# A change to a kernel

A Trainium2 kernel in raw Bass. Each change is traced through the code before it is run; then its result is given, and at the end why.

## The inputs

The reference program's inputs, by name, type and shape:

~~~text
x: float32 [32, 128, 128]
ctx_1024: float32 [32, 77, 128]
mask_1x1xSxS2_fk1: float32 [1, 1, 128, 77]
L0_attn_w_qkv: float32 [128, 3072]
L0_attn_w_gates: float32 [128, 16]
L0_attn_w_out: float32 [1024, 128]
L0_xattn_wq: float32 [128, 128]
L0_xattn_bq: float32 [128]
L0_xattn_wk: float32 [128, 128]
L0_xattn_bk: float32 [128]
L0_xattn_wv: float32 [128, 128]
L0_xattn_bv: float32 [128]
L0_xattn_wo: float32 [128, 128]
L0_xattn_bo: float32 [128]
L0_ffn_Wr: float32 [128, 8]
L0_ffn_W1: float32 [8, 128, 512]
L0_ffn_b1: float32 [8, 512]
L0_ffn_W2: float32 [8, 512, 128]
L0_ffn_b2: float32 [8, 128]
~~~

## The kernel

This version passes the check below. Parts that the changes do not touch are left out, as marked.

~~~python
from contextlib import ExitStack
import concourse.bass as bass
from concourse import mybir
ALU = mybir.AluOpType
ACT = mybir.ActivationFunctionType
AX = mybir.AxisListType
F32 = mybir.dt.float32
BF16 = mybir.dt.bfloat16
I32 = mybir.dt.int32
P = 128
B = 32
H, DH = 16, 64
INNER = H * DH
NCH = INNER // P
SOFTCAP = 50.0
S2 = 77
XD = P // H
NE, FF = 8, 512
NFC = FF // P
REGION = B * P + P
NT = 40
ROW = P + 4
PROB, TOKEN = P, P + 1
NOBODY = 8000.0
EPS = 1e-5
HEAD_W = DH + 1
def head_of(wave, k):
    return 8 * (wave // 2) + 2 * k + wave % 2
class Chain:
    def __init__(self, eng, sem, per):
        self.eng, self.sem, self.per = eng, sem, per
    def start(self, batch):
        self.base, self.k = batch * self.per, 0
    def link(self, ins):
        self.k += 1
        ins.then_inc(self.sem, 1)
        self.eng.wait_ge(self.sem, self.base + self.k)
    def end(self):
        assert self.k == self.per, (self.k, self.per)
def at_least(eng, sem, value):
    if not isinstance(value, int) or value > 0:
        eng.wait_ge(sem, value)
def has(n, low, high):
    return not isinstance(n, int) or low <= n <= high
def run_steps(eng, step, early=lambda: None):
    step(-1, 1)
    step(0, 0)
    step(0, 1)
    early()
    step(1, 0)
    step(1, 1)
    with eng.Fori(2, B // 2 - 1) as i:
        step(i, 0)
        step(i, 1)
    for i in (B // 2 - 1, B // 2):
        step(i, 0)
        step(i, 1)
def decoder_layer(nc, x, xT, ctxT, mask, w_qkv, w_gates, w_out, wq, bq, wk, bk, wv, bv, wo, bo,
                  Wr, W1, b1, W2, b2, out):
    out_rows = out.rearrange("b s d -> (b s) d")
    scratch = nc.dram_tensor("scratch", [NE * REGION + P, ROW], F32, kind="Internal").ap()
    with ExitStack() as ctx:
        def sb(name, shape, dt=F32):
            return ctx.enter_context(nc.sbuf_tensor(name, shape, dt))
        def sem(name):
            return ctx.enter_context(nc.semaphore(name))
        ps = ctx.enter_context(nc.psum_tensor("ps", [P, 8, 512], F32))
# ... lines 68 to 72 left out
        bv_sb, bo_sb = sb("bv_sb", [S2, P]), sb("bo_sb", [P, P])
# ... lines 74 to 76 left out
        mask_sb = sb("mask_sb", [P, S2])
        ident = sb("ident", [P, P])
        before = sb("before", [P, P])
        ones = sb("ones", [P, P])
# ... lines 81 to 91 left out
        v1 = [sb(f"v1{u}", [P, H, HEAD_W]) for u in range(2)]
        probs = [sb(f"probs{g}", [P, 4, P]) for g in range(4)]
        gate_z, gate_e, gate_1, gate = (sb(f"gate_{s}", [P, H]) for s in ("z", "e", "1", "g"))
# ... lines 95 to 98 left out
        y1 = sb("y1", [P, P])
        y2 = sb("y2", [P, P])
        bn = sb("bn", [P, 2, 6])
        mv = sb("mv", [P, 2, 2])
        var_eps = sb("var_eps", [P, 2])
        rstd = sb("rstd", [P, 2])
        x1 = [sb(f"x1_{u}", [P, P]) for u in range(2)]
        x1_bo = sb("x1_bo", [P, P])
        x1T = sb("x1T", [P, P])
# ... lines 108 to 110 left out
        logits = sb("logits", [P, H, S2])
        lmax = sb("lmax", [P, H])
        xprobsT = sb("xprobsT", [S2, H, P])
        xrec = sb("xrec", [P, P])
        xattnT = sb("xattnT", [P, P])
        row = [sb(f"row{u}", [P, ROW]) for u in range(2)]
        x2T = sb("x2T", [P, P])
        r_max = sb("r_max", [P, 1])
        r_low = sb("r_low", [P, NE])
        r_exp = sb("r_exp", [P, NE])
        r_sum = sb("r_sum", [P, 1])
        r_key = sb("r_key", [P, NE])
        r_first = sb("r_first", [P, 1])
        one_hot = sb("one_hot", [P, NE])
        counted = sb("counted", [P, NE])
        r_pos = sb("r_pos", [P, NE])
# ... lines 127 to 163 left out
        proj_ready, qk_kept, v_kept = sem("proj_ready"), sem("qk_kept"), sem("v_kept")
# ... lines 165 to 169 left out
        gate_exp_done = sem("gate_exp_done")
        stats_done, rstd_done = sem("stats_done"), sem("rstd_done")
        x1_done, x1_bo_done, x2_done = sem("x1_done"), sem("x1_bo_done"), sem("x2_done")
        x1T_ready, x1T_kept = sem("x1T_ready"), sem("x1T_kept")
        qkv1_ready, qkv1_kept = sem("qkv1_ready"), sem("qkv1_kept")
        xscores_ready, xscores_kept = sem("xscores_ready"), sem("xscores_kept")
        shifted, xexp_done = sem("shifted"), sem("xexp_done")
        xpT_ready, xpT_kept = sem("xpT_ready"), sem("xpT_kept")
        xav_ready, xattnT_kept = sem("xav_ready"), sem("xattnT_kept")
        y2_ready, y2_kept = sem("y2_ready"), sem("y2_kept")
        x2T_ready, x2T_kept = sem("x2T_ready"), sem("x2T_kept")
        router_ready, router_kept, r_exp_done = sem("router_ready"), sem("router_kept"), sem("r_exp_done")
        one_hot_done, place_ready, place_kept = sem("one_hot_done"), sem("place_ready"), sem("place_kept")
        row_done = sem("row_done")
        scattered = [sem(f"scattered{u}") for u in range(2)]
        dve_s, dve_x, dve_r, dve_t = sem("dve_s"), sem("dve_x"), sem("dve_r"), sem("dve_t")
# ... lines 186 to 198 left out
        N_FIRST, N_OTHER, N_FFN = 3, 10, 2
        N_POOL_CONST = 26
# ... lines 201 to 203 left out
        def _(sp):
            def load_batch(i, u):
                b = 2 * i + u
                if not (isinstance(b, int) and b < 2):
                    at_least(sp, y_ready, b - 1)
                sp.dma_start(xT_sb[u][:], xT[:, bass.ds(b * P, P)]).then_inc(xT_loaded[u], 16)
                at_least(sp, qkv1_ready, b - 1)
                sp.dma_start(ctx_sb[u][:], ctxT[:, bass.ds(b * S2, S2)]).then_inc(ctx_loaded[u], 16)
                if not (isinstance(b, int) and b < 2):
                    at_least(sp, y_kept, b)
                sp.dma_start(x_sb[u][:], x[bass.ds(b * P, P), :]).then_inc(x_loaded[u], 16)
            sp.dma_start(wqkv_sb[:], w_qkv).then_inc(first_w, 16)
            sp.dma_start(xT_sb[0][:], xT[:, 0:P]).then_inc(xT_loaded[0], 16)
            sp.dma_start(wg_sb[:], w_gates).then_inc(first_w, 16)
            sp.dma_start(wout_sb[:], w_out.rearrange("(c p) d -> p c d", p=P)).then_inc(first_w, 16)
            sp.dma_start(xT_sb[1][:], xT[:, P:2 * P]).then_inc(xT_loaded[1], 16)
            for u in range(2):
                sp.dma_start(ctx_sb[u][:], ctxT[:, u * S2:(u + 1) * S2]).then_inc(ctx_loaded[u], 16)
                sp.dma_start(x_sb[u][:], x[u * P:(u + 1) * P, :]).then_inc(x_loaded[u], 16)
            for dst, src in ((wq_sb, wq), (wk_sb, wk), (wv_sb, wv), (wo_sb, wo), (bq_sb, bq), (bk_sb, bk),
                             (wr_sb, Wr), (mask_sb, mask)):
                sp.dma_start(dst[:], src).then_inc(other_w, 16)
            sp.dma_start(bv_sb[:], bv.partition_broadcast(S2)).then_inc(other_w, 16)
            sp.dma_start(bo_sb[:], bo.partition_broadcast(P)).then_inc(other_w, 16)
            sp.dma_start(b_in[0][:], b1.rearrange("e (q f) -> (e q) f", q=P // NE)).then_inc(b_loaded, 16)
            sp.dma_start(b_in[1][:], b2.rearrange("e (q f) -> (e q) f", q=P // NE)).then_inc(b_loaded, 16)
            sp.dma_start(w1_sb[:, :].rearrange("p (e f) -> p e f", e=NE),
                         W1.rearrange("e d f -> d e f")).then_inc(ffn_w, 16)
            sp.dma_start(w2_sb[:, :].rearrange("p (e c d) -> p e c d", e=NE, c=NFC),
                         W2.rearrange("e (c p) d -> p e c d", p=P)).then_inc(ffn_w, 16)
            with sp.Fori(1, B // 2) as i:
                load_batch(i, 0)
                load_batch(i, 1)
            sp.wait_ge(b_split, 1)
            for w, dst in enumerate((b1_3, b2_3)):
                for k in range(3):
                    sp.dma_start(dst[k:k + 1, :], b_part[w][k][:]).then_inc(b_placed, 16)
            sp.wait_ge(table_done, 2)
            sp.wait_ge(tails_written, 16 * (NE + 1))
            sp.wait_ge(scattered[0], 16 * (B // 2))
            sp.wait_ge(scattered[1], 16 * (B // 2))
            def load_tile(jj, k):
                start = sp.value_load(row_at[0:1, bass.ds(4 * jj + k, 1)], min_val=0, max_val=NE * REGION)
                at_least(sp, stats3_done, 4 * jj + k - 3)
                sp.dma_start(trow[k][:], scratch[bass.ds(start, P), :]).then_inc(trow_loaded[k], 16)
            for k in range(4):
                load_tile(0, k)
            with sp.Fori(1, NT // 4) as jj:
                for k in range(4):
                    load_tile(jj, k)
            for k in range(4):
                sp.wait_ge(out_written[k], 16 * (NT // 4))
        @block.gpsimd
        def _(pool):
            def select(out_ap, in_ap, pattern, op, base=0, cm=0, fill=0.0):
                return pool.affine_select(out=out_ap, in_=in_ap, pattern=pattern, compare_op=op,
                                          fill=fill, base=base, channel_multiplier=cm)
            count = [0]
            def const(ins):
                ins.then_inc(pool_const, 1)
                count[0] += 1
            def settle():
                pool.wait_ge(pool_const, count[0])
# ... lines 267 to 297 left out
            pool.dma_start(scratch[NE * REGION:NE * REGION + P, :], nobody_row[:]).then_inc(tails_written, 16)
            def take_wait():
                pool.sem_inc(pool_passed, 1)
            def step(i, u):
                n = 2 * i + u
                m, r = n - 1, n - 2
                def causal(g):
                    at_least(pool, exp_done, 4 * n + g + 1)
                    take_wait()
                    select(probs[g][:], probs[g][:], [[0, 4], [1, P]], ALU.is_ge, cm=-1).then_inc(causal_done, 1)
                if has(n, 0, B - 1):
                    causal(0)
                    causal(1)
                if has(n, 2, B + 1):
                    at_least(pool, row_done, r + 1)
                    take_wait()
                    pool.indirect_dma_start(scratch[0:NE * REGION, :], bass.IndirectOffsetOnAxis(pos_i[u][:, 0:1], 0),
                                            row[u][:], None).then_inc(scattered[u], 16)
                if has(n, 0, B - 1):
                    causal(2)
                    causal(3)
                if has(n, 0, B):
                    a, z = (0 if has(n, 0, B - 1) else 1), (2 if has(n, 1, B) else 1)
                    at_least(pool, stats_done, 2 * n + 1 if has(n, 0, B - 1) else 2 * B)
                    take_wait()
                    pool.tensor_scalar(var_eps[:, a:z], mv[:, a:z, 1], EPS, None, ALU.add).then_inc(pool_ln, 1)
                    pool.wait_ge(pool_ln, n + 1)
                    take_wait()
                    pool.tensor_tensor(rstd[:, a:z], var_eps[:, a:z], half_neg[:, a:z], ALU.pow).then_inc(rstd_done, 1)
                if has(n, 0, B - 1):
                    at_least(pool, x1_done, n + 1)
                    take_wait()
                    pool.tensor_tensor(x1_bo[:], x1[u][:], bo_sb[:], ALU.add).then_inc(x1_bo_done, 1)
            pool.wait_ge(other_w, 16 * N_OTHER)
            run_steps(pool, step)
            pool.wait_ge(tail_done, 1)
            for e in range(NE):
                pool.indirect_dma_start(scratch[0:NE * REGION, :], bass.IndirectOffsetOnAxis(tail_i[:, e:e + 1], 0),
                                        nobody_row[:], None).then_inc(tails_written, 16)
            def tile(jj, k):
                j = 4 * jj + k
                pool.wait_ge(stats3_done, j + 1)
                take_wait()
                pool.tensor_scalar(var3[:], mv3[k % 2][:, 1:2], EPS, None, ALU.add).then_inc(pool_3, 1)
                pool.wait_ge(pool_3, j + 1)
                take_wait()
                pool.tensor_tensor(rstd3[k % 2][:], var3[:], half_neg[:, 0:1], ALU.pow).then_inc(rstd3_done, 1)
                pool.wait_ge(x3_done, j + 1)
                take_wait()
                pool.indirect_dma_start(out_rows, bass.IndirectOffsetOnAxis(tok_i[k][:, 0:1], 0), x3[k][:], None,
                                        bounds_check=B * P - 1, oob_is_err=False).then_inc(out_written[k], 16)
            with pool.Fori(0, NT // 4) as jj:
                for k in range(4):
                    tile(jj, k)
        @block.scalar
        def _(act):
            def step(i, u):
                n = 2 * i + u
                m, r = n - 1, n - 2
                def capped(g):
                    at_least(act, scores_ready, 4 * n + g + 1)
                    nc.scalar.activation(probs[g][:], ps[:, g % 2, :].rearrange("p (h i) -> p h i", h=4), ACT.Tanh,
                                         scale=1.0 / (DH ** 0.5 * SOFTCAP)).then_inc(tanh_done, 1)
                def exped(g):
                    act.wait_ge(tanh_done, 4 * n + g + 1)
                    nc.scalar.activation(probs[g][:], probs[g][:], ACT.Exp, scale=SOFTCAP).then_inc(exp_done, 1)
                if has(n, 0, B - 1):
                    capped(0)
                    capped(1)
                    exped(0)
                    exped(1)
                    at_least(act, y_kept, n + 1)
                    nc.scalar.activation(gate_e[:], gate_z[:], ACT.Exp, scale=-1.0).then_inc(gate_exp_done, 1)
                if has(n, 2, B + 1):
                    at_least(act, one_hot_done, r + 1)
                    nc.scalar.activation(r_exp[:], r_low[:], ACT.Exp, accum_out=r_sum[:]).then_inc(r_exp_done, 1)
                if has(n, 0, B - 1):
                    capped(2)
                    capped(3)
                    exped(2)
                    exped(3)
                if has(n, 1, B):
                    at_least(act, shifted, m + 1)
                    nc.scalar.activation(logits[:], logits[:], ACT.Exp).then_inc(xexp_done, 1)
                if has(n, -1, B - 2):
                    at_least(act, proj_ready, 6 * (n + 1) + 5)
                    nc.scalar.copy(v1[1 - u][:, 0:H // 2, 0:DH],
                                   ps[:, 6, :].rearrange("p (h d) -> p h d", d=DH)).then_inc(v_kept, 1)
                if has(n, 1, B):
                    for g in range(4):
                        at_least(act, xpT_ready, 4 * m + g + 1)
                        nc.scalar.copy(xprobsT[:, 4 * g:4 * g + 4, :],
                                       ps[0:S2, 2 + g, :].rearrange("p (h i) -> p h i", h=4)).then_inc(xpT_kept, 1)
                if has(n, -1, B - 2):
                    at_least(act, proj_ready, 6 * (n + 1) + 6)
                    nc.scalar.copy(v1[1 - u][:, H // 2:H, 0:DH],
                                   ps[:, 7, :].rearrange("p (h d) -> p h d", d=DH)).then_inc(v_kept, 1)
            act.wait_ge(pool_const, N_POOL_CONST)
            run_steps(act, step)
            def gelu(j, k):
                act.wait_ge(hid_ready, j + 1)
                nc.scalar.activation(hid[k % 2][:], ps[:, 2 + k % 2, :], ACT.Gelu).then_inc(gelu_done, 1)
            def keep_hidT(j, k):
                act.wait_ge(hidT_ready, j + 1)
                nc.scalar.copy(hidT[k % 2][:], ps[:, 4 + k % 2, :].rearrange("p (c i) -> p c i", c=NFC)).then_inc(
                    hidT_kept, 1)
            gelu(0, 0)
            with act.Fori(0, NT // 4 - 1) as jj:
                for k in range(4):
                    keep_hidT(4 * jj + k, k)
                    gelu(4 * jj + k + 1, k + 1)
            for j in range(NT - 4, NT):
                keep_hidT(j, j)
                if j + 1 < NT:
                    gelu(j + 1, j + 1)
        @block.vector
        def _(dve):
            S, X, R = Chain(dve, dve_s, 8), Chain(dve, dve_x, 3), Chain(dve, dve_r, 9)
            T = Chain(dve, dve_t, 10 + 14)
            def step(i, u):
                n = 2 * i + u
# ... lines 419 to 422 left out
                R.start(r)
                def keep_qk(j):
                    if has_p:
                        at_least(dve, proj_ready, 6 * (n + 1) + j + 1)
                        bank, dst = (2, 3, 6, 7)[j], (qT, kT)[j // 2][1 - u]
                        dve.tensor_copy(dst[:, 4 * (j % 2):4 * (j % 2) + 4, :],
                                        ps[:, bank, :].rearrange("p (c t) -> p c t", c=4)).then_inc(qk_kept, 1)
                def normalise(half):
                    at_least(dve, av_ready, 2 * n + half + 1)
                    both = ps[:, 0:2, 0:4 * HEAD_W].rearrange("p g (k d) -> p g k d", d=HEAD_W)
                    g = gate[:, 8 * half:8 * half + 8].rearrange("p (k g) -> p g k", g=2)
                    S.link(dve.reciprocal(rsum[:], both[:, :, :, DH]))
                    S.link(dve.tensor_tensor(rgate[:], rsum[:], g, ALU.mult))
                    dst = attn[:, 512 * half:512 * half + 512].rearrange("p (k g d) -> p g k d", g=2, d=DH)
                    dve.tensor_tensor(dst, both[:, :, :, 0:DH],
                                      rgate[:].unsqueeze(3).broadcast_to([P, 2, 4, DH]),
                                      ALU.mult).then_inc(attn_kept, 1)
                if has_r:
                    at_least(dve, x2T_ready, r + 1)
                    dve.tensor_copy(x2T[:], ps[:, 4, 0:P]).then_inc(x2T_kept, 1)
                if has_x:
                    at_least(dve, x1T_ready, m + 1)
                    dve.tensor_copy(x1T[:], ps[:, 6, 0:P]).then_inc(x1T_kept, 1)
                keep_qk(0)
                if has_r:
                    at_least(dve, router_ready, r + 1)
                    lg = ps[:, 5, 0:NE]
# ... lines 450 to 453 left out
                    dve.tensor_scalar(one_hot[:], falling[:], r_first[:, 0:1], None,
                                      ALU.is_equal).then_inc(one_hot_done, 1)
                if has_x:
                    at_least(dve, qkv1_ready, m + 1)
# ... lines 458 to 461 left out
                    dve.tensor_tensor(v_diag, ps[0:S2, 7, 2 * P:3 * P].rearrange("p (c h d) -> p c h d", c=4, h=4),
                                      bv_sb[:, :].rearrange("p (c h d) -> p c h d", c=4, h=4),
                                      ALU.add).then_inc(qkv1_kept, 1)
                keep_qk(1)
                if has_r:
                    at_least(dve, place_ready, r + 1)
                    R.link(dve.tensor_tensor(r_pos[:], ps[:, 4, P:P + NE], one_hot[:], ALU.mult))
                    R.link(dve.tensor_tensor(counted[:], counted[:], one_hot[:], ALU.add))
                    R.link(dve.tensor_reduce(pos_f[:], r_pos[:], AX.X, ALU.add))
                    R.link(dve.tensor_copy(pos_i[u][:], pos_f[:]))
                    R.link(dve.tensor_scalar(row[u][:, TOKEN:TOKEN + 1], row[u][:, TOKEN:TOKEN + 1], 2.0 * P, None,
                                             ALU.add))
                    dve.wait_ge(r_exp_done, r + 1)
                    dve.reciprocal(row[u][:, PROB:PROB + 1], r_sum[:]).then_inc(row_done, 1)
                keep_qk(2)
                if has_x:
                    for g in range(4):
                        at_least(dve, xscores_ready, 4 * m + g + 1)
                        dve.scalar_tensor_tensor(logits[:, 4 * g:4 * g + 4, :],
                                                 ps[:, 2 + g, 0:4 * S2].rearrange("p (h k) -> p h k", h=4),
                                                 XD ** -0.5, mask_sb[:].unsqueeze(1).broadcast_to([P, 4, S2]),
                                                 ALU.mult, ALU.add).then_inc(xscores_kept, 1)
                    dve.wait_ge(xscores_kept, 4 * m + 4)
                    X.link(dve.tensor_reduce(lmax[:], logits[:], AX.X, ALU.max))
                    dve.tensor_tensor(logits[:], logits[:], lmax[:].unsqueeze(2).broadcast_to([P, H, S2]),
                                      ALU.subtract).then_inc(shifted, 1)
                if has_s:
                    at_least(dve, gate_exp_done, n + 1)
                    S.link(dve.tensor_scalar(gate_1[:], gate_e[:], 1.0, None, ALU.add))
                    S.link(dve.reciprocal(gate[:], gate_1[:]))
                    normalise(0)
                keep_qk(3)
                if has_s:
                    normalise(1)
                    for k in range(2):
# ... lines 497 to 499 left out
                if has_x:
                    at_least(dve, xav_ready, m + 1)
                    X.link(dve.reciprocal(xrec[:], ps[:, 6, P:2 * P]))
                    dve.tensor_tensor(xattnT[:], ps[:, 6, 0:P], xrec[:], ALU.mult).then_inc(xattnT_kept, 1)
                if has(n, -1, B - 1):
                    at_least(dve, y_ready, n + 2)
# ... lines 506 to 512 left out
                if has_s:
                    S.link(dve.bn_stats(bn[:, 0, :], y1[:]))
                    dve.sem_inc(dve_passed, 1)
                    dve.bn_aggr(mv[:, 0, :], bn[:, 0, :]).then_inc(stats_done, 1)
                    S.end()
                if has_x:
                    at_least(dve, y2_ready, m + 1)
                    dve.wait_ge(x1_bo_done, m + 1)
                    dve.tensor_tensor(y2[:], ps[:, 7, 0:P], x1_bo[:], ALU.add).then_inc(y2_kept, 1)
                    dve.wait_ge(y2_kept, m + 1)
                    X.link(dve.bn_stats(bn[:, 1, :], y2[:]))
                    dve.sem_inc(dve_passed, 1)
                    dve.bn_aggr(mv[:, 1, :], bn[:, 1, :]).then_inc(stats_done, 1)
                    X.end()
                if has(n, 0, B):
                    at_least(dve, rstd_done, n + 1)
                if has_s:
                    dve.tensor_scalar(x1[u][:], y1[:], mv[:, 0, 0:1], rstd[:, 0:1], ALU.subtract,
                                      ALU.mult).then_inc(x1_done, 1)
                if has_x:
                    at_least(dve, scattered[1 - u], 16 * (i - 1 + u))
                    dve.tensor_scalar(row[1 - u][:, 0:P], y2[:], mv[:, 1, 0:1], rstd[:, 1:2], ALU.subtract,
                                      ALU.mult).then_inc(x2_done, 1)
                if has_r:
                    R.end()
            def split_biases():
                dve.wait_ge(b_loaded, 32)
                for w in range(2):
                    T.link(dve.tensor_copy(b_part[w][0][:], b_in[w][:]))
                    T.link(dve.tensor_tensor(b_rest[w][:], b_in[w][:], b_part[w][0][:], ALU.subtract))
                    T.link(dve.tensor_copy(b_part[w][1][:], b_rest[w][:]))
                    T.link(dve.tensor_tensor(b_rest[w][:], b_rest[w][:], b_part[w][1][:], ALU.subtract))
                    T.link(dve.tensor_copy(b_part[w][2][:], b_rest[w][:]))
                dve.memset(ones_3[:], 1.0).then_inc(b_split, 1)
            v_diag = bass.AP(v_exp[:].tensor, v_exp[:].offset, [list(v_exp[:].ap[0]), [P, 4], [32 + XD, 4], [1, XD]])
            dve.wait_ge(pool_const, N_POOL_CONST)
            dve.tensor_reduce(in_group[:], head_rows[:, :].rearrange("p (g k) -> p k g", g=4), AX.X,
                              ALU.add).then_inc(dve_const, 1)
            dve.wait_ge(other_w, 16 * N_OTHER)
            dve.tensor_scalar(mask_sb[:], mask_sb[:], -1.0e9, None, ALU.mult).then_inc(dve_const, 1)
            dve.wait_ge(dve_const, 2)
            T.start(0)
# ... lines 555 to 564 left out
            def over_tiles(t):
                return t[0:1, :].unsqueeze(1).broadcast_to([1, NT + 1, NE])
# ... lines 567 to 576 left out
            def keep_xeT(j, k):
                dve.wait_ge(xeT_ready, j + 1)
                dve.tensor_copy(xeT[k % 2][:], ps[:, k % 2, 0:P]).then_inc(xeT_kept, 1)
            def residual(j, k, jj):
                dve.wait_ge(y3_ready, j + 1)
                at_least(dve, x3_done, j - 1)
                dve.scalar_tensor_tensor(y3[k % 2][:], ps[:, 6 + k % 2, 0:P], trow[k][:, PROB:PROB + 1],
                                         trow[k][:, 0:P], ALU.mult, ALU.add).then_inc(y3_kept, 1)
                at_least(dve, out_written[k], 16 * jj)
                dve.tensor_copy(tok_i[k][:], trow[k][:, TOKEN:TOKEN + 1])
                dve.wait_ge(y3_kept, j + 1)
                dve.bn_stats(bn3[:], y3[k % 2][:]).then_inc(dve_3, 1)
                dve.wait_ge(dve_3, j + 1)
                dve.sem_inc(dve_passed, 1)
                dve.bn_aggr(mv3[k % 2][:], bn3[:]).then_inc(stats3_done, 1)
            def norm3(j, k):
                dve.wait_ge(rstd3_done, j + 1)
                dve.tensor_scalar(x3[k][:], y3[k % 2][:], mv3[k % 2][:, 0:1], rstd3[k % 2][:, 0:1], ALU.subtract,
                                  ALU.mult).then_inc(x3_done, 1)
# ... lines 596 to 615 left out
        def _(pe):
            mm, tr = pe.matmul, pe.transpose
            def step(i, u):
                n = 2 * i + u
                m, r = n - 1, n - 2
                has_s, has_x, has_r, has_p = (has(n, 0, B - 1), has(n, 1, B), has(n, 2, B + 1), has(n, -1, B - 2))
                def scores(g):
                    if g == 0:
                        at_least(pe, qk_kept, 4 * (n + 1))
                        at_least(pe, attnT_kept, 2 * n)
                    else:
                        at_least(pe, tanh_done, 4 * n + 2)
                    for k in range(4):
                        for w in range(2):
                            h = head_of(g + w, k)
                            rows = slice(DH * (h % 2), DH * (h % 2) + DH)
                            last = mm(ps[:, w, k * P:(k + 1) * P], kT[u][rows, h // 2, :], qT[u][rows, h // 2, :],
                                      start=True, stop=True)
                            if k == 3:
                                last.then_inc(scores_ready, 1)
                def project(j):
                    if not has_p:
                        return
                    bank = (2, 3, 6, 7, 6, 7)[j]
                    xt = xT_sb[1 - u]
                    if j == 0:
                        pe.wait_ge(xT_loaded[1 - u], 16 * (i + u + 1))
                        at_least(pe, y_kept, n + 1)
                    elif j == 1:
                        at_least(pe, xpT_kept, 4 * (n - 2) + 2)
                    elif j == 4:
                        at_least(pe, qk_kept, 4 * (n + 1) + 3)
                    elif j == 5:
                        at_least(pe, qk_kept, 4 * (n + 1) + 4)
                    if j < 4:
                        for c in range(4):
                            e = (j // 2) * INNER + (4 * (j % 2) + c) * P
                            last = mm(ps[:, bank, c * P:(c + 1) * P], wqkv_sb[:, e:e + P], xt[:], start=True, stop=True)
                    else:
                        e = 2 * INNER + 512 * (j - 4)
                        last = mm(ps[:, bank, :], xt[:], wqkv_sb[:, e:e + 512], start=True, stop=True)
                    last.then_inc(proj_ready, 1)
                def weigh(half):
                    if half == 0:
                        at_least(pe, tanh_done, 4 * n + 4)
                        at_least(pe, v_kept, 2 * (n + 1))
                    else:
                        at_least(pe, attn_kept, 2 * n + 1)
                    for w in range(2):
                        g = 2 * half + w
                        at_least(pe, causal_done, 4 * n + g + 1)
                        for k in range(4):
                            last = mm(ps[:, w, k * HEAD_W:(k + 1) * HEAD_W], probs[g][:, k, :],
                                      v1[u][:, head_of(g, k), :], start=True, stop=True)
                    last.then_inc(av_ready, 1)
                if has_s:
                    if isinstance(n, int) and n < 2:
                        pe.wait_ge(v_kept, 2 * (n + 1))
                    scores(0)
                if has_r:
                    at_least(pe, xpT_kept, 4 * (n - 2) + 3)
                    at_least(pe, x2_done, r + 1)
                    tr(ps[:, 4, 0:P], row[u][:, 0:P], ident[:]).then_inc(x2T_ready, 1)
                if has_x:
                    at_least(pe, xattnT_kept, n - 1)
                    at_least(pe, x1_done, m + 1)
                    tr(ps[:, 6, 0:P], x1[1 - u][:], ident[:]).then_inc(x1T_ready, 1)
                project(0)
                if has_r:
                    at_least(pe, x2T_kept, r + 1)
                    at_least(pe, xpT_kept, 4 * (n - 1))
                    mm(ps[:, 5, 0:NE], x2T[:], wr_sb[:], start=True, stop=True).then_inc(router_ready, 1)
                if has_s:
                    scores(2)
                if has_x:
                    at_least(pe, y2_kept, n - 1)
                    at_least(pe, x1T_kept, m + 1)
                    at_least(pe, ctx_loaded[1 - u], 16 * (i + u))
                    mm(ps[:, 7, 0:P], wq_sb[:], x1T[:], start=True, stop=True)
                    mm(ps[:, 7, P:P + S2], wk_sb[:], ctx_sb[1 - u][:], start=True, stop=True)
                    mm(ps[0:S2, 7, 2 * P:3 * P], ctx_sb[1 - u][:], wv_sb[:], start=True,
                       stop=True).then_inc(qkv1_ready, 1)
                project(1)
                if has_r:
                    at_least(pe, one_hot_done, r + 1)
                    mm(ps[:, 4, P:P + NE], before[:], one_hot[:], start=True, stop=False)
                    mm(ps[:, 4, P:P + NE], ones[:], counted[:], start=False, stop=True).then_inc(place_ready, 1)
                project(2)
                if has_x:
                    at_least(pe, qkv1_kept, m + 1)
                    for g in range(4):
                        if has_p and g < 2:
                            at_least(pe, qk_kept, 4 * (n + 1) + g + 1)
                        elif g == 0:
                            at_least(pe, y_kept, min(n + 1, B + 1))
                        elif g == 1:
                            at_least(pe, xpT_kept, 4 * (n - 2) + 2)
                        elif g == 2 and has_r:
                            at_least(pe, row_done, r + 1)
                        elif g == 3 and has_r:
                            at_least(pe, one_hot_done, r + 1)
                        rows = slice(32 * g, 32 * g + 32)
                        mm(ps[:, 2 + g, 0:4 * S2], q1T[rows, :], k_exp[rows, :, :].rearrange("p h k -> p (h k)"),
                           start=True, stop=True).then_inc(xscores_ready, 1)
                if has_s:
                    weigh(0)
                project(3)
                project(4)
                if has_s:
                    weigh(1)
                if has_x:
                    at_least(pe, xexp_done, m + 1)
                    for g in range(4):
                        at_least(pe, xscores_kept, 4 * m + g + 1)
                        for k in range(4):
                            last = tr(ps[0:S2, 2 + g, k * P:(k + 1) * P], logits[:, 4 * g + k, :], ident[:])
                        last.then_inc(xpT_ready, 1)
                project(5)
                if has_s:
                    at_least(pe, attn_kept, 2 * n + 2)
                    for w in range(2):
                        for c in range(4):
                            last = tr(ps[:, w, c * P:(c + 1) * P], attn[:, (4 * w + c) * P:(4 * w + c + 1) * P],
                                      ident[:])
                        last.then_inc(attnT_ready, 1)
                if has_x:
                    at_least(pe, xpT_kept, 4 * m + 4)
                    if has_p:
                        at_least(pe, v_kept, 2 * (n + 1) + 1)
                    for what, col in ((None, 0), (ones_exp, P)):
                        for k in range(4):
                            for c in range(4):
                                lhsT = v_exp[:, 4 * c + k, :] if what is None else what[:, k, :]
                                last = mm(ps[32 * c:32 * c + 32, 6, col:col + P], lhsT, xprobsT[:, 4 * c + k, :],
                                          start=(k == 0), stop=(k == 3))
                    last.then_inc(xav_ready, 1)
                if has(n, -1, B - 1):
                    if isinstance(n, int) and n < 0:
# ... lines 754 to 773 left out
            def T(j, k, jj):
                pe.wait_ge(trow_loaded[k], 16 * (jj + 1))
                at_least(pe, xeT_kept, j - 1)
                tr(ps[:, k % 2, 0:P], trow[k][:, 0:P], ident[:]).then_inc(xeT_ready, 1)
            def hidden(j, k, e):
                pe.wait_ge(xeT_kept, j + 1)
                at_least(pe, gelu_done, j - 1)
                mm(ps[:, 2 + k % 2, :], ones_3[:], b1_3[:, bass.ds(e * FF, FF)], start=True, stop=False)
                mm(ps[:, 2 + k % 2, :], xeT[k % 2][:], w1_sb[:, bass.ds(e * FF, FF)], start=False,
                   stop=True).then_inc(hid_ready, 1)
            def hidden_T(j, k):
                pe.wait_ge(gelu_done, j + 1)
                at_least(pe, hidT_kept, j - 1)
                for c in range(NFC):
                    last = tr(ps[:, 4 + k % 2, c * P:(c + 1) * P], hid[k % 2][:, c * P:(c + 1) * P], ident[:])
                last.then_inc(hidT_ready, 1)
            def output(j, k, e):
                pe.wait_ge(hidT_kept, j + 1)
                at_least(pe, y3_kept, j - 1)
                mm(ps[:, 6 + k % 2, 0:P], ones_3[:], b2_3[:, bass.ds(e * P, P)], start=True, stop=False)
                for c in range(NFC):
                    last = mm(ps[:, 6 + k % 2, 0:P], hidT[k % 2][:, c, :], w2_sb[:, bass.ds(e * FF + c * P, P)],
                              start=False, stop=(c == NFC - 1))
                last.then_inc(y3_ready, 1)
            def expert(j):
                return pe.value_load(exp_at[0:1, bass.ds(j, 1)], min_val=0, max_val=NE - 1)
# ... lines 800 to 805 left out
            def four(jj, last):
                e = [expert(4 * jj + k) for k in range(4 if last else 5)]
                for k in range(4):
                    j = 4 * jj + k
                    if not last or k < 2:
                        T(j + 2, (k + 2) % 4, jj + (k + 2) // 4)
                    hidden_T(j, k)
                    if not last or k < 3:
                        hidden(j + 1, k + 1, e[k + 1])
                    output(j, k, e[k])
# ... lines 816 to 819 left out
_OUT = (B, P, P)
def kernel(x, ctx_1024, mask_1x1xSxS2_fk1, L0_attn_w_qkv, L0_attn_w_gates, L0_attn_w_out,
# ... lines 822 to 841 left out
    for name, a in arrays.items():
        a = np.ascontiguousarray(a)
        ins[f"in_{name}"] = a
        args.append(nc.dram_tensor(f"in_{name}", a.shape, mybir.dt.from_np(a.dtype), kind="ExternalInput").ap())
    out = nc.dram_tensor("out", _OUT, F32, kind="ExternalOutput").ap()
# ... lines 847 to 850 left out
~~~

## The check

Each version is built for the chip and then run in the instruction-level simulator with its race detector on. The run must end, and the outputs must be finite and agree with the reference within bounds. A version can fail by a data race, a semaphore race, a deadlock, NaN or inf, wrong values, a read of memory that it has not written, or a refusal by the build. The simulator fills memory that was never written with NaN and refuses most reads of bytes that still belong to an earlier tile.

## Change 1, to the kernel above

~~~diff
--- before.py
+++ after.py
@@ -305,17 +305,20 @@
                     at_least(pool, exp_done, 4 * n + g + 1)
                     take_wait()
                     select(probs[g][:], probs[g][:], [[0, 4], [1, P]], ALU.is_ge, cm=-1).then_inc(causal_done, 1)
+                if has(n, 1, B):
+                    at_least(pool, x1_done, m + 1)
+                    take_wait()
+                    pool.tensor_tensor(x1_bo[:], x1[1 - u][:], bo_sb[:], ALU.add).then_inc(x1_bo_done, 1)
                 if has(n, 0, B - 1):
                     causal(0)
                     causal(1)
+                    causal(2)
+                    causal(3)
                 if has(n, 2, B + 1):
                     at_least(pool, row_done, r + 1)
                     take_wait()
                     pool.indirect_dma_start(scratch[0:NE * REGION, :], bass.IndirectOffsetOnAxis(pos_i[u][:, 0:1], 0),
                                             row[u][:], None).then_inc(scattered[u], 16)
-                if has(n, 0, B - 1):
-                    causal(2)
-                    causal(3)
                 if has(n, 0, B):
                     a, z = (0 if has(n, 0, B - 1) else 1), (2 if has(n, 1, B) else 1)
                     at_least(pool, stats_done, 2 * n + 1 if has(n, 0, B - 1) else 2 * B)
@@ -324,10 +327,6 @@
                     pool.wait_ge(pool_ln, n + 1)
                     take_wait()
                     pool.tensor_tensor(rstd[:, a:z], var_eps[:, a:z], half_neg[:, a:z], ALU.pow).then_inc(rstd_done, 1)
-                if has(n, 0, B - 1):
-                    at_least(pool, x1_done, n + 1)
-                    take_wait()
-                    pool.tensor_tensor(x1_bo[:], x1[u][:], bo_sb[:], ALU.add).then_inc(x1_bo_done, 1)
             pool.wait_ge(other_w, 16 * N_OTHER)
             run_steps(pool, step)
             pool.wait_ge(tail_done, 1)
@@ -368,30 +367,28 @@
                     exped(1)
                     at_least(act, y_kept, n + 1)
                     nc.scalar.activation(gate_e[:], gate_z[:], ACT.Exp, scale=-1.0).then_inc(gate_exp_done, 1)
-                if has(n, 2, B + 1):
-                    at_least(act, one_hot_done, r + 1)
-                    nc.scalar.activation(r_exp[:], r_low[:], ACT.Exp, accum_out=r_sum[:]).then_inc(r_exp_done, 1)
                 if has(n, 0, B - 1):
                     capped(2)
                     capped(3)
                     exped(2)
                     exped(3)
-                if has(n, 1, B):
-                    at_least(act, shifted, m + 1)
-                    nc.scalar.activation(logits[:], logits[:], ACT.Exp).then_inc(xexp_done, 1)
-                if has(n, -1, B - 2):
-                    at_least(act, proj_ready, 6 * (n + 1) + 5)
-                    nc.scalar.copy(v1[1 - u][:, 0:H // 2, 0:DH],
-                                   ps[:, 6, :].rearrange("p (h d) -> p h d", d=DH)).then_inc(v_kept, 1)
-                if has(n, 1, B):
-                    for g in range(4):
-                        at_least(act, xpT_ready, 4 * m + g + 1)
-                        nc.scalar.copy(xprobsT[:, 4 * g:4 * g + 4, :],
-                                       ps[0:S2, 2 + g, :].rearrange("p (h i) -> p h i", h=4)).then_inc(xpT_kept, 1)
-                if has(n, -1, B - 2):
-                    at_least(act, proj_ready, 6 * (n + 1) + 6)
-                    nc.scalar.copy(v1[1 - u][:, H // 2:H, 0:DH],
-                                   ps[:, 7, :].rearrange("p (h d) -> p h d", d=DH)).then_inc(v_kept, 1)
+                if has(n, 2, B + 1):
+                    at_least(act, one_hot_done, r + 1)
+                    nc.scalar.activation(r_exp[:], r_low[:], ACT.Exp, accum_out=r_sum[:]).then_inc(r_exp_done, 1)
+                for half in range(2):
+                    if has(n, 1, B):
+                        at_least(act, shifted, 2 * m + half + 1)
+                        part = logits[:, 8 * half:8 * half + 8, :]
+                        nc.scalar.activation(part, part, ACT.Exp).then_inc(xexp_done, 1)
+                    if has(n, -1, B - 2):
+                        at_least(act, proj_ready, 6 * (n + 1) + 5 + half)
+                        nc.scalar.copy(v1[1 - u][:, 8 * half:8 * half + 8, 0:DH],
+                                       ps[:, 6 + half, :].rearrange("p (h d) -> p h d", d=DH)).then_inc(v_kept, 1)
+                    if has(n, 1, B):
+                        for g in (2 * half, 2 * half + 1):
+                            at_least(act, xpT_ready, 4 * m + g + 1)
+                            nc.scalar.copy(xprobsT[:, 4 * g:4 * g + 4, :],
+                                           ps[0:S2, 2 + g, :].rearrange("p (h i) -> p h i", h=4)).then_inc(xpT_kept, 1)
             act.wait_ge(pool_const, N_POOL_CONST)
             run_steps(act, step)
             def gelu(j, k):
@@ -412,7 +409,7 @@
                     gelu(j + 1, j + 1)
         @block.vector
         def _(dve):
-            S, X, R = Chain(dve, dve_s, 8), Chain(dve, dve_x, 3), Chain(dve, dve_r, 9)
+            S, X, R = Chain(dve, dve_s, 8), Chain(dve, dve_x, 4), Chain(dve, dve_r, 9)
             T = Chain(dve, dve_t, 10 + 14)
             def step(i, u):
                 n = 2 * i + u
@@ -437,13 +434,24 @@
                     dve.tensor_tensor(dst, both[:, :, :, 0:DH],
                                       rgate[:].unsqueeze(3).broadcast_to([P, 2, 4, DH]),
                                       ALU.mult).then_inc(attn_kept, 1)
+                keep_qk(0)
+                if has(n, 1, B + 1):
+                    at_least(dve, rstd_done, n)
+                if has_x:
+                    dve.tensor_scalar(x1[1 - u][:], y1[:], mv[:, 0, 0:1], rstd[:, 0:1], ALU.subtract,
+                                      ALU.mult).then_inc(x1_done, 1)
+                if has_r:
+                    at_least(dve, scattered[u], 16 * (i - 1))
+                    dve.tensor_scalar(row[u][:, 0:P], y2[:], mv[:, 1, 0:1], rstd[:, 1:2], ALU.subtract,
+                                      ALU.mult).then_inc(x2_done, 1)
+                keep_qk(1)
+                if has_x:
+                    at_least(dve, x1T_ready, m + 1)
+                    dve.tensor_copy(x1T[:], ps[:, 4, 0:P]).then_inc(x1T_kept, 1)
                 if has_r:
                     at_least(dve, x2T_ready, r + 1)
-                    dve.tensor_copy(x2T[:], ps[:, 4, 0:P]).then_inc(x2T_kept, 1)
-                if has_x:
-                    at_least(dve, x1T_ready, m + 1)
-                    dve.tensor_copy(x1T[:], ps[:, 6, 0:P]).then_inc(x1T_kept, 1)
-                keep_qk(0)
+                    dve.tensor_copy(x2T[:], ps[:, 5, 0:P]).then_inc(x2T_kept, 1)
+                keep_qk(2)
                 if has_r:
                     at_least(dve, router_ready, r + 1)
                     lg = ps[:, 5, 0:NE]
@@ -462,10 +470,14 @@
                     dve.tensor_tensor(v_diag, ps[0:S2, 7, 2 * P:3 * P].rearrange("p (c h d) -> p c h d", c=4, h=4),
                                       bv_sb[:, :].rearrange("p (c h d) -> p c h d", c=4, h=4),
                                       ALU.add).then_inc(qkv1_kept, 1)
-                keep_qk(1)
+                if has_s:
+                    at_least(dve, gate_exp_done, n + 1)
+                    S.link(dve.tensor_scalar(gate_1[:], gate_e[:], 1.0, None, ALU.add))
+                    S.link(dve.reciprocal(gate[:], gate_1[:]))
+                    normalise(0)
                 if has_r:
                     at_least(dve, place_ready, r + 1)
-                    R.link(dve.tensor_tensor(r_pos[:], ps[:, 4, P:P + NE], one_hot[:], ALU.mult))
+                    R.link(dve.tensor_tensor(r_pos[:], ps[:, 5, P:P + NE], one_hot[:], ALU.mult))
                     R.link(dve.tensor_tensor(counted[:], counted[:], one_hot[:], ALU.add))
                     R.link(dve.tensor_reduce(pos_f[:], r_pos[:], AX.X, ALU.add))
                     R.link(dve.tensor_copy(pos_i[u][:], pos_f[:]))
@@ -473,24 +485,22 @@
                                              ALU.add))
                     dve.wait_ge(r_exp_done, r + 1)
                     dve.reciprocal(row[u][:, PROB:PROB + 1], r_sum[:]).then_inc(row_done, 1)
-                keep_qk(2)
-                if has_x:
-                    for g in range(4):
-                        at_least(dve, xscores_ready, 4 * m + g + 1)
-                        dve.scalar_tensor_tensor(logits[:, 4 * g:4 * g + 4, :],
-                                                 ps[:, 2 + g, 0:4 * S2].rearrange("p (h k) -> p h k", h=4),
-                                                 XD ** -0.5, mask_sb[:].unsqueeze(1).broadcast_to([P, 4, S2]),
-                                                 ALU.mult, ALU.add).then_inc(xscores_kept, 1)
-                    dve.wait_ge(xscores_kept, 4 * m + 4)
-                    X.link(dve.tensor_reduce(lmax[:], logits[:], AX.X, ALU.max))
-                    dve.tensor_tensor(logits[:], logits[:], lmax[:].unsqueeze(2).broadcast_to([P, H, S2]),
-                                      ALU.subtract).then_inc(shifted, 1)
-                if has_s:
-                    at_least(dve, gate_exp_done, n + 1)
-                    S.link(dve.tensor_scalar(gate_1[:], gate_e[:], 1.0, None, ALU.add))
-                    S.link(dve.reciprocal(gate[:], gate_1[:]))
-                    normalise(0)
-                keep_qk(3)
+                for half in range(2):
+                    if has_x:
+                        for g in (2 * half, 2 * half + 1):
+                            at_least(dve, xscores_ready, 4 * m + g + 1)
+                            dve.scalar_tensor_tensor(logits[:, 4 * g:4 * g + 4, :],
+                                                     ps[:, 2 + g, 0:4 * S2].rearrange("p (h k) -> p h k", h=4),
+                                                     XD ** -0.5, mask_sb[:].unsqueeze(1).broadcast_to([P, 4, S2]),
+                                                     ALU.mult, ALU.add).then_inc(xscores_kept, 1)
+                        heads = slice(8 * half, 8 * half + 8)
+                        dve.wait_ge(xscores_kept, 4 * m + 2 * half + 2)
+                        X.link(dve.tensor_reduce(lmax[:, heads], logits[:, heads, :], AX.X, ALU.max))
+                        dve.tensor_tensor(logits[:, heads, :], logits[:, heads, :],
+                                          lmax[:, heads].unsqueeze(2).broadcast_to([P, H // 2, S2]),
+                                          ALU.subtract).then_inc(shifted, 1)
+                    if half == 0:
+                        keep_qk(3)
                 if has_s:
                     normalise(1)
                     for k in range(2):
@@ -524,15 +534,6 @@
                     dve.sem_inc(dve_passed, 1)
                     dve.bn_aggr(mv[:, 1, :], bn[:, 1, :]).then_inc(stats_done, 1)
                     X.end()
-                if has(n, 0, B):
-                    at_least(dve, rstd_done, n + 1)
-                if has_s:
-                    dve.tensor_scalar(x1[u][:], y1[:], mv[:, 0, 0:1], rstd[:, 0:1], ALU.subtract,
-                                      ALU.mult).then_inc(x1_done, 1)
-                if has_x:
-                    at_least(dve, scattered[1 - u], 16 * (i - 1 + u))
-                    dve.tensor_scalar(row[1 - u][:, 0:P], y2[:], mv[:, 1, 0:1], rstd[:, 1:2], ALU.subtract,
-                                      ALU.mult).then_inc(x2_done, 1)
                 if has_r:
                     R.end()
             def split_biases():
@@ -633,7 +634,7 @@
                                       start=True, stop=True)
                             if k == 3:
                                 last.then_inc(scores_ready, 1)
-                def project(j):
+                def project(j, chunk=None):
                     if not has_p:
                         return
                     bank = (2, 3, 6, 7, 6, 7)[j]
@@ -648,13 +649,14 @@
                     elif j == 5:
                         at_least(pe, qk_kept, 4 * (n + 1) + 4)
                     if j < 4:
-                        for c in range(4):
+                        for c in range(4) if chunk is None else (chunk,):
                             e = (j // 2) * INNER + (4 * (j % 2) + c) * P
                             last = mm(ps[:, bank, c * P:(c + 1) * P], wqkv_sb[:, e:e + P], xt[:], start=True, stop=True)
                     else:
                         e = 2 * INNER + 512 * (j - 4)
                         last = mm(ps[:, bank, :], xt[:], wqkv_sb[:, e:e + 512], start=True, stop=True)
-                    last.then_inc(proj_ready, 1)
+                    if chunk is None or chunk == 3:
+                        last.then_inc(proj_ready, 1)
                 def weigh(half):
                     if half == 0:
                         at_least(pe, tanh_done, 4 * n + 4)
@@ -668,25 +670,33 @@
                             last = mm(ps[:, w, k * HEAD_W:(k + 1) * HEAD_W], probs[g][:, k, :],
                                       v1[u][:, head_of(g, k), :], start=True, stop=True)
                     last.then_inc(av_ready, 1)
+                def transpose_probs(half):
+                    at_least(pe, xexp_done, 2 * m + half + 1)
+                    for g in (2 * half, 2 * half + 1):
+                        at_least(pe, xscores_kept, 4 * m + g + 1)
+                        for k in range(4):
+                            last = tr(ps[0:S2, 2 + g, k * P:(k + 1) * P], logits[:, 4 * g + k, :], ident[:])
+                        last.then_inc(xpT_ready, 1)
                 if has_s:
                     if isinstance(n, int) and n < 2:
                         pe.wait_ge(v_kept, 2 * (n + 1))
                     scores(0)
+                project(0)
+                project(1)
+                if has_s:
+                    scores(2)
+                if has_x:
+                    at_least(pe, xpT_kept, 4 * (n - 2) + 3)
+                    at_least(pe, x1_done, m + 1)
+                    tr(ps[:, 4, 0:P], x1[1 - u][:], ident[:]).then_inc(x1T_ready, 1)
                 if has_r:
-                    at_least(pe, xpT_kept, 4 * (n - 2) + 3)
+                    at_least(pe, xpT_kept, 4 * (n - 1))
                     at_least(pe, x2_done, r + 1)
-                    tr(ps[:, 4, 0:P], row[u][:, 0:P], ident[:]).then_inc(x2T_ready, 1)
-                if has_x:
-                    at_least(pe, xattnT_kept, n - 1)
-                    at_least(pe, x1_done, m + 1)
-                    tr(ps[:, 6, 0:P], x1[1 - u][:], ident[:]).then_inc(x1T_ready, 1)
-                project(0)
+                    tr(ps[:, 5, 0:P], row[u][:, 0:P], ident[:]).then_inc(x2T_ready, 1)
+                project(2)
                 if has_r:
                     at_least(pe, x2T_kept, r + 1)
-                    at_least(pe, xpT_kept, 4 * (n - 1))
                     mm(ps[:, 5, 0:NE], x2T[:], wr_sb[:], start=True, stop=True).then_inc(router_ready, 1)
-                if has_s:
-                    scores(2)
                 if has_x:
                     at_least(pe, y2_kept, n - 1)
                     at_least(pe, x1T_kept, m + 1)
@@ -695,42 +705,36 @@
                     mm(ps[:, 7, P:P + S2], wk_sb[:], ctx_sb[1 - u][:], start=True, stop=True)
                     mm(ps[0:S2, 7, 2 * P:3 * P], ctx_sb[1 - u][:], wv_sb[:], start=True,
                        stop=True).then_inc(qkv1_ready, 1)
-                project(1)
+                if has_s:
+                    weigh(0)
                 if has_r:
                     at_least(pe, one_hot_done, r + 1)
-                    mm(ps[:, 4, P:P + NE], before[:], one_hot[:], start=True, stop=False)
-                    mm(ps[:, 4, P:P + NE], ones[:], counted[:], start=False, stop=True).then_inc(place_ready, 1)
-                project(2)
+                    mm(ps[:, 5, P:P + NE], before[:], one_hot[:], start=True, stop=False)
+                    mm(ps[:, 5, P:P + NE], ones[:], counted[:], start=False, stop=True).then_inc(place_ready, 1)
                 if has_x:
                     at_least(pe, qkv1_kept, m + 1)
-                    for g in range(4):
+                for g in range(4):
+                    if has_x:
                         if has_p and g < 2:
                             at_least(pe, qk_kept, 4 * (n + 1) + g + 1)
                         elif g == 0:
                             at_least(pe, y_kept, min(n + 1, B + 1))
                         elif g == 1:
                             at_least(pe, xpT_kept, 4 * (n - 2) + 2)
-                        elif g == 2 and has_r:
+                        elif g == 3 and has_r:
                             at_least(pe, row_done, r + 1)
-                        elif g == 3 and has_r:
-                            at_least(pe, one_hot_done, r + 1)
                         rows = slice(32 * g, 32 * g + 32)
                         mm(ps[:, 2 + g, 0:4 * S2], q1T[rows, :], k_exp[rows, :, :].rearrange("p h k -> p (h k)"),
                            start=True, stop=True).then_inc(xscores_ready, 1)
-                if has_s:
-                    weigh(0)
-                project(3)
+                    project(3, g)
                 project(4)
+                if has_x:
+                    transpose_probs(0)
                 if has_s:
                     weigh(1)
-                if has_x:
-                    at_least(pe, xexp_done, m + 1)
-                    for g in range(4):
-                        at_least(pe, xscores_kept, 4 * m + g + 1)
-                        for k in range(4):
-                            last = tr(ps[0:S2, 2 + g, k * P:(k + 1) * P], logits[:, 4 * g + k, :], ident[:])
-                        last.then_inc(xpT_ready, 1)
                 project(5)
+                if has_x:
+                    transpose_probs(1)
                 if has_s:
                     at_least(pe, attn_kept, 2 * n + 2)
                     for w in range(2):
~~~

### Trace

1. Hunks in order.
- Pool `step`: the `x1_bo` add moves from the end of step n (batch n) to step n+1 (batch m=n-1), ahead of `causal(0)`; `causal(2)`, `causal(3)` move ahead of the scatter.
- Act: `r_exp` moves after `exped(3)`; the logits Exp is split into halves on `shifted` and `xexp_done` (two per batch); v copies and xprobsT copies are interleaved by half.
- DVE: `Chain(dve, dve_x, 4)`; x1 and row normalisation move to the next step; `x1T` reads bank 4, `x2T` and `r_pos` read bank 5; `normalise(0)` moves before the router position block; shift and max go by half; `keep_qk` moves.
- PE: `project(j, chunk)`, `transpose_probs(half)`; x1 transpose to bank 4, x2 transpose and place to bank 5; `weigh(0)` before place; `project(3, g)` interleaved with cross scores.

2. Chain counts. X links per batch: lmax half 0, lmax half 1, xrec, bn_stats = 4, equal to the new `per`. S: gate_1, gate, two per normalise (4), then two before bn_stats in the omitted lines plus bn_stats; unchanged at 8. R order is unchanged. X.base needs `X.start(m)`, in omitted lines 419-422; X.k continues in order. Closed.

3. `project(3, g)` in the prologue n=-1: has_x is false, has_p true; the loop over g runs outside has_x and issues chunks 0..3; `proj_ready` increments only at chunk 3. For j=3 no wait is printed in project, so repeated chunks add none. `keep_qk(3)` waits 6(n+1)+4: j order 0,1,2,3,4,5 on PE is kept. Closed.

4. Bank 7 before `project(3)`: it held qkv1 (m), read by DVE until `qkv1_kept`. PE `at_least(pe, qkv1_kept, m + 1)` precedes the g loop. With has_x false (n=0,-1) n=0: m=-1, nothing in bank 7 from qkv1; v of batch 0 was copied: `v_kept` 2(n+1) waited before `scores(0)` for n<2. y2 in bank 7 of batch n-2 is covered by `y2_kept >= n-1`. qkv1 writing bank 7 after project(5) of the previous step (v of batch n): v_kept 2(n+1) was formerly waited in `weigh(0)`, after qkv1; here too. In the previous step, does anything wait v_kept before the y2 matmul? Lines 754-773 hide y2; it wrote bank 7 in step n-1 after project(5), so it had to be ordered behind the v copy there. For n=1, `v_kept` is explicit; at n=2 y2 of step 1 precedes. Closed as far as printed.

5. Bank 6 and `project(2)`. Before, `tr(ps[:, 6...])` waited `xattnT_kept >= n-1` ahead of x1T, and project(2) overwrote bank 6 after x1T_kept. That removed wait, `at_least(pe, xattnT_kept, n - 1)`, protected the previous step's cross output (batch n-2) in bank 6 from being overwritten. Question: does anything else cover it? Project(2) has no own wait. In step n-1 the y2 matmul needs `xattnT` of batch n-2, so PE must have waited `xattnT_kept` n-1 for it in the omitted lines. Also at step n, PE waits `x1_done >= m+1 = n` before project(2); DVE issues x1 for batch m in step n, after its step n-1 `xattnT` instruction, which incremented on completion; further, rstd_done n follows stats_done of step n-1, whose y2 statistics follow y2_ready, hence PE's y2 and xattnT. Covered transitively. Also v's first half in bank 6 (batch n, project(4) in step n-1): xav in step n-1 waited `v_kept 2n+1`. For n=0: `v_kept` 2 is waited. Closed.

6. Bank 4. Uses in step n: x1T transpose, cross scores g=2, probability transposes g=2. The transpose waits `xpT_kept >= 4(n-2)+3`, which is the third copy of batch n-2: copies through g=2 of batches 0..n-2 number 4(n-2)+3. Good. Cross scores g=2 overwrite bank 4 after x1T is read: qkv1 matmul waited `x1T_kept >= m+1`. With has_r, formerly g=2 waited row_done because place was in bank 4; place is now bank 5, so removal fits. Router hides no bank 4 use. Closed.

7. Bank 5. Uses: x2T transpose (cols 0..127), router (cols 0..7), place (cols 128..135), scores g=3, prob transposes g=3. x2T transpose waits `xpT_kept >= 4(n-1)`: all of batches 0..n-2. At n=B+1, 4*32=128, total copies 128. Router overwrites cols 0..7 after `x2T_kept r+1`. Place writes bank 5 with `start=True`: DVE reads `lg` in the same bank. PE waits `one_hot_done r+1` before place; DVE's lg reads come before one_hot in the chain; R links wait completions. `before`/`ones` accumulation is one group of two matmuls with nothing between. Scores g=3 wait `row_done r+1`, after r_pos was read and linked. Act's r_exp reads r_low in SBUF, not lg. Closed. When has_x is false (n=B+1) no scores follow.

8. Cyclic waits, middle step n. PE order: scores(0), project 0, 1, scores(2), x1T, x2T, project 2, router, qkv1, weigh(0), place, scores g with project(3,g), project 4, transpose_probs(0), weigh(1), project 5, transpose_probs(1), attnT, xav, ...
DVE: keep_qk0, rstd_done n, x1, row, keep_qk1, x1T copy, x2T copy, keep_qk2, router/one_hot, qkv1 copies, gate, normalise(0), place block, scores half 0, shift 0, keep_qk3, scores half 1, shift 1, normalise(1), y1...
keep_qk2 needs project(2): no wait beyond x1T, x2T transposes, satisfied by x1, row. `normalise(0)` needs av_ready: weigh(0) needs tanh 4n+4, causal 4n+1, 4n+2, before which pool waits x1_done n (DVE early). PE's weigh(0) precedes place; weigh(0)'s own waits depend on no DVE work later than x1_done, and the PE waits before it need only DVE work ahead of normalise(0). Place needs one_hot, done before normalise(0). DVE r_exp_done: Act needs exped(2), exped(3), from capped(2), needing scores_ready from scores(2), which waits tanh_done 4n+2. Fine. gate_exp needs y_kept n+1 from the previous step. Cross scores g=0 wait `qk_kept 4(n+1)+1`, g=1 +2: kept early. project(3) chunks need none of DVE beyond qkv1. keep_qk(3) on DVE lies between halves: needs project(3,3), which follows scores g=3 and row_done; DVE row_done is earlier. Good. project(4) waits qk_kept +3 (keep_qk2). transpose_probs(0) waits xexp 2m+1: Act half 0 needs `shifted 2m+1`, before DVE keep_qk3. weigh(1) waits attn_kept 2n+1. project(5) waits qk_kept +4. Act half 0: exp, v copy needing project(4), xprobsT copies needing transposes 0; half 1: exp needs shifted 2m+2, v copy project(5), which PE issues after weigh(1), needing causal 4n+4 from pool: Act exped(3) done earlier. transposes 1 wait xexp 2m+2. No cycle.

9. Pool: causal(2..3) before the scatter need exp 4n+4, no dependence on row. Then row_done r+1. The stats wait 2n+1 counts bn_aggr of step n: previous steps give 2n-1 at step n (step 0 gives 1, others 2). At n, S then X: 2n+1 total. Good. DVE's y2 needs `x1_bo_done m+1`, supplied early in step n. Pool's rstd overwrite at step n: DVE readers x1 and row of step n precede bn in DVE order, and pool waits stats.

10. mv hazards: `bn_aggr(mv[:,0])` in step n overwrites mv read by x1 in step n earlier; y1 is rewritten in step n by omitted lines after x1 reads it; both are same-engine writes after reads, covered because DVE waits `x1T_ready` in between, which PE gives after waiting `x1_done`. Completion visibility: x1 reader of y1 was earlier followed by y1 writes in the next step too. y2 likewise; row[u] read of y2 precedes the y2 write.
The scattered wait: old, at step n with slot 1-u for batch m: 16(i-1+u). New, batch r=n-2 in slot u, needs prior batch r-2 scattered: slot u count before r is i-1. 16(i-1). Good; first r=0,i=1 waits 0. row[u] TOKEN update follows it in order.

11. x1 slots: x1[1-u] for batch m at step n; prior readers of that slot: PE transpose of batch m-2 and pool x1_bo of m-2, in step n-2. DVE's x1T_ready and x1_bo_done waits there cover both. x1_bo rewritten at step n: y2 of batch m-1 read it in step n-1; pool passed stats_done 2n-1 at step n-1, whose bn_stats count includes S and X of step n-1, X last, after y2_kept. Order: stats 2(n-1)+1 is the X count. Covered; and x1_done n is later still. x1_bo race closed.

12. Logits hazards: DVE scores half 0 for batch m+1 overwrite logits rows read by PE transposes of m; DVE waits xscores_ready issued by PE after them, PE completing in order. Half 1 DVE scores write logits[8:16] while Act Exp acts on [0:8]: disjoint. lmax halves likewise disjoint; lmax half rewritten after its subtract, behind DVE's own waits on later X links. PE half 0 transposes write bank 2,3 after `xscores_kept 4m+g+1`. Act copies half 0 read bank 2,3 while PE writes 4,5: different banks. Next project(0) into bank 2: step n+1's now comes first, before x1T. Its waits: `y_kept >= n+1` covers bank 2, where scores/y reside; formerly identical with project(0) after x2T and x1T transposes, whose wait `xpT_kept 4(n-2)+3` preceded it. Bank 2 needs copy g=0 of batch n-2: PE's xav in step n-1 waited xpT_kept 4(n-1). Covered. project(1) waits 4(n-2)+2 itself.

13. xT slots and project(2): qT/kT written by keep_qk for batch n+1, slot 1-u, whose readers were scores of step n-1. keep_qk(0) depends on proj of step n, after those on PE. v1[1-u] writes: Act waits proj 5, readers weigh of n-1 earlier on PE. attn/probs: probs causal unaffected; `capped(g)` overwrites probs[g] read by weigh in step n-1: scores_ready of n follows. gate: DVE gate write after normalise(1) of the previous step. gate_e rewritten by Act after y_kept n+1 rather than a gate_1 wait; DVE gate_1 read of step n-1 precedes y_kept n+1 (DVE, linked). r_exp/r_low: one_hot_done r+1 holds; r_low rewrite next step is after DVE waited r_exp_done. r_sum rewritten by Act after one_hot_done of next, following row_done reader in order, with x2 and later work between; formerly identical.

14. Semaphore monotone counts: scores' `has_p` false path, n=31: g=0 waits y_kept min(32,33). n=32 (B): 33. project skipped. Bank 3 at n=31: xpT_kept 4*29+2. Bank 3 had no project; fine. At n=32: rstd_done n for has(n,1,B+1): n=33 waits 33; pool gives increments for n=0..32, 33 total. stats at n=32: 2B=64 wait; 64 is reached. a=1,z=2 fits. x1_done at n=32 is batch 31: has_x true. row at n=33 batch 31: done.
Prologue n=0: DVE rstd not waited. n=1: rstd_done 1, pool step 0 supplies it. Pool step 0's a=0,z=1; fine.
`m`,`r` negative bases: row_done at r symbolic fine. In Fori, `4*(n-2)+3` is an affine value, as earlier.

15. Tail after the last step: omitted DVE tail waits (555-576) and PE tail may wait counts of x1/x2/row; bank 4/5 tail uses follow. These lines are unaltered; whether any tail wait names `shifted` or `xexp_done` with old totals is unseen. The row u scatter waits 16·B/2 are kept. DVE in the last step n=33 still finishes R with row_done, as before.

16. Operand legality: `logits[:, heads, :]`, `lmax[:, heads].unsqueeze(2).broadcast_to([P, 8, S2])` are ordinary free-dim views; pool touches only SBUF (x1, bo_sb, x1_bo), which the Trainium skill on PSUM requires. Matmul chunk outputs stay in one 2 KiB bank. Bank × quadrant collision for PE writing bank 5 place while DVE reads: DVE's lg reads ended by `one_hot_done`. PE writing bank 7 chunk by chunk: DVE's read waits proj count. Bank 6 project(2) against DVE: x1T no longer uses it; qkv1_kept governs 7 only. Normalise(0) reads banks 0, 1 while PE writes 5, then 2-7; weigh(1) into 0, 1 waits attn_kept 2n+1. Bank 0/1 scores(2) before weigh(0): tanh 4n+4 waited. Closed.

17. Weighing. Counts, bank moves and the interleaving close on printed lines. The riskiest new access is `project(2)` over bank 6 without the removed `xattnT_kept` wait; `at_least(pe, x1_done, m + 1)`, behind the previous step's statistics, closes it. For n=1..33 the x1 wait exists only with has_x, and project(2) needs has_p (n ≤ 30), so it holds there. Residual doubt lies in unseen tail lines. The forecast is a pass.

Verdict before the run: it passes the check (chance of passing: 77 in 100).

### Result

The version passed the check.

## Why change 1 passed

A near version failed with a data race:

~~~text
PsumBankConflict: PSUM bank conflict (core 0): DVE READ(ps) and the earlier PE WRITE(ps) both use PSUM bank 4, partitions 0-31, and nothing orders them: the earlier instruction is PE instruction #236 and engine DVE is only synchronized with PE instructions through #235.
Prior Instruction I-2608 :  PE Matmult wait:S[x1_done]>=2 out=[dt.float32@ps_set+2176:[[4096, 128], [1, 128]]] in=[dt.float32@ident_set:[[128, 128], [1, 128]], dt.float32@x1_1_set:[[128, 128], [1, 128]]] start_tensor_calc=True stop_tensor_calc=True is_transpose=True tile_size=(128, 128) tile_position=(0, 0)  update:S[x1T_ready]++1
[cut]
~~~

From that version to this one:

~~~diff
--- before.py
+++ after.py
@@ -446,10 +446,10 @@
                                       ALU.mult).then_inc(x2_done, 1)
                 keep_qk(1)
+                if has_x:
+                    at_least(dve, x1T_ready, m + 1)
+                    dve.tensor_copy(x1T[:], ps[:, 4, 0:P]).then_inc(x1T_kept, 1)
                 if has_r:
                     at_least(dve, x2T_ready, r + 1)
-                    dve.tensor_copy(x2T[:], ps[:, 4, 0:P]).then_inc(x2T_kept, 1)
-                if has_x:
-                    at_least(dve, x1T_ready, m + 1)
-                    dve.tensor_copy(x1T[:], ps[:, 4, P:2 * P]).then_inc(x1T_kept, 1)
+                    dve.tensor_copy(x2T[:], ps[:, 5, 0:P]).then_inc(x2T_kept, 1)
                 keep_qk(2)
                 if has_r:
@@ -686,16 +686,15 @@
                 if has_s:
                     scores(2)
-                if has_r:
-                    at_least(pe, xpT_kept, 4 * (n - 2) + 3)
-                    at_least(pe, x2_done, r + 1)
-                    tr(ps[:, 4, 0:P], row[u][:, 0:P], ident[:]).then_inc(x2T_ready, 1)
                 if has_x:
                     at_least(pe, xpT_kept, 4 * (n - 2) + 3)
                     at_least(pe, x1_done, m + 1)
-                    tr(ps[:, 4, P:2 * P], x1[1 - u][:], ident[:]).then_inc(x1T_ready, 1)
+                    tr(ps[:, 4, 0:P], x1[1 - u][:], ident[:]).then_inc(x1T_ready, 1)
+                if has_r:
+                    at_least(pe, xpT_kept, 4 * (n - 1))
+                    at_least(pe, x2_done, r + 1)
+                    tr(ps[:, 5, 0:P], row[u][:, 0:P], ident[:]).then_inc(x2T_ready, 1)
                 project(2)
                 if has_r:
                     at_least(pe, x2T_kept, r + 1)
-                    at_least(pe, xpT_kept, 4 * (n - 1))
                     mm(ps[:, 5, 0:NE], x2T[:], wr_sb[:], start=True, stop=True).then_inc(router_ready, 1)
                 if has_x:
~~~

The easiest place to break is the pair of transposes that PE issues back to back, x1 and then x2, while DVE copies the first result out. The version writes x1 to `ps[:, 4, 0:P]` and x2 to `ps[:, 5, 0:P]`, so the copy `dve.tensor_copy(x1T[:], ps[:, 4, 0:P])` and the x2 transpose use different banks. PE next returns to bank 4 for the scores of g=2, after `at_least(pe, x1T_kept, m + 1)` in the qkv1 block. It returns to bank 5 for the router only after `at_least(pe, x2T_kept, r + 1)`.

The near version put x2 in columns 0:P and x1 in columns P:2*P of bank 4, x2 first. DVE waited for `x2T_ready` and read bank 4. Nothing ordered that read against the x1 transpose, PE #236, whose output at `ps_set+2176` is 4*512 + 128: bank 4, column P. The message gives DVE as synchronised only through #235. It does not print the DVE instruction; the x2T copy is the likely one. `S[x1_done]>=2` fits m=1, n=2, the first step with both transposes.

The deciding rule, in the message and the Trainium skill's PSUM page alike, is that accesses of two engines need order per bank and quadrant; the page has it even for disjoint columns.

On a chip. No chip run of this version is shown, and a pass in the simulator leaves that open.

The trace in hindsight. The forecast was right. One step is false, without effect on the verdict: step 2 counts two S links in the omitted lines, which would make nine. The printed lines hold seven (gate_1, gate, four in the two normalise calls, and bn_stats), so `Chain(dve, dve_s, 8)` leaves one, and the diff adds or removes no S link. Steps 6 and 7 decided it: they list the uses of banks 4 and 5 separately and close each on `x1T_kept`, `x2T_kept` and `row_done`. The trace never asked what happens if DVE copies one transpose while PE issues the other, the fault of the near version. Step 17 called bank 6 under `project(2)` the riskiest access; its transitive order through `x1_done` holds, but no run shows that place failing. Steps 2, 4, 5, 13 and 15 rest partly on left-out lines: `X.start`, the y2 block, the `y_kept` place and the tails. The pass settles those doubts for the simulator only.

To carry over. When two PE results read separately by DVE are moved next to each other in issue order, check that they lie in different PSUM banks, or that the second write waits for the first read, or that the first read waits for the second write, as with qkv1 in bank 7. Disjoint columns of one bank and quadrant do not separate them.
